# Transformer layer: causal ALiBi attention and gated feed-forward, with layer normalisation

A Trainium2 kernel in raw Bass, and a series of changes to it. Each change is traced through the code, then its result is given.

The kernel runs three phases: `project` builds Q, K (as three bf16 parts) and V, `attention` computes causal softmax attention in two passes per loop iteration, and `ffn` applies the output projection, normalisations and the gated layers. In `attention`, `plan` gives PE and VectorE one common list of ring entries: units compute block maxima through the two slots of `max_psum`, and a turn transposes the negated maxima of a query block. GpSimd sends those maxima into two extra rows of `Qs` with `send_max`, PE then forms score tiles, ScalarE exponentiates them into `probs`, and PE weighs V into `y_psum`. ScalarE copies the sums to `acc`, VectorE and GpSimd normalise them, and ScalarE stores the result. Semaphores with running counts order the engines and the reuse of each slot.

## The inputs

The reference program's inputs, by name, type and shape:

~~~text
L0_attn_x: float32 [1, 4096, 256]
L0_attn_W_attn: float32 [256, 768]
L0_attn_b_attn: float32 [768]
L0_attn_W_proj: float32 [256, 256]
L0_attn_b_proj: float32 [256]
L0_ffn_w1_w: float32 [1024, 256]
L0_ffn_w1_s: float32 [1024]
L0_ffn_w2_w: float32 [1024, 256]
L0_ffn_w2_s: float32 [1024]
L0_ffn_h1_w: float32 [1024, 1024]
L0_ffn_h1_s: float32 [1024]
L0_ffn_h2_w: float32 [1024, 1024]
L0_ffn_h2_s: float32 [1024]
L0_ffn_w3_w: float32 [256, 1024]
L0_ffn_w3_s: float32 [256]
~~~

## The kernel

This version passes the check below. Parts that the changes do not touch are left out, as marked.

~~~python
from contextlib import ExitStack
import concourse.bass as bass
from concourse import mybir
ALU = mybir.AluOpType
ACT = mybir.ActivationFunctionType
F32 = mybir.dt.float32
F32R = mybir.dt.float32r
I32 = mybir.dt.int32
BF16 = mybir.dt.bfloat16
U16 = mybir.dt.uint16
AX_X = mybir.AxisListType.X
P = 128
TB = 512
DMA = 16
EPS = 1e-5
Q_PART = (0, 0, 1, 0, 2, 1)
K_PART = (0, 1, 0, 2, 0, 1)
ALIBI = 4
PROJECT_AFTER = (0, 3)
TRANSPOSE_AFTER = (1, 1)
BEYOND_F32R = 0xFFF
def project(nc, dram, T, C, H):
    NT = T // TB
    KC = C // P
    MQK = 2 * C // P
    SUB = TB // P
    D = C // H
    G = H // 4
    SCALE = float(D) ** -0.5
    assert NT % 2 == 0 and 2 * D == 32
    with ExitStack() as ctx:
        def sb(name, shape, dt):
            return ctx.enter_context(nc.sbuf_tensor(name, shape, dt))
        def sem(name):
            return ctx.enter_context(nc.semaphore(name))
# ... lines 36 to 44 left out
        qk_psum = ctx.enter_context(nc.psum_tensor("qk_psum", [P, MQK, TB], F32))
        v_psum = ctx.enter_context(nc.psum_tensor("v_psum", [P, SUB // 2, 2, C], F32))
# ... lines 47 to 61 left out
        def _(sp):
            sp.dma_start(w_qkv[:], dram["w_attn"].rearrange("(k p) n -> p k n", p=P)).then_inc(w_loaded, DMA)
            sp.dma_start(b_qk[:], dram["b_qk"]).then_inc(w_loaded, DMA)
            sp.dma_start(b_v[:], dram["b_v"]).then_inc(w_loaded, DMA)
            for stored in (*parts_stored, *v_stored):
                sp.sem_inc(stored, 1)
            part_dst = dram["parts"].rearrange("c (m p) (n t) -> n m p c t", p=P, t=TB)
            v_dst = dram["v_ones"].rearrange("g p (n s) e -> n g p s e", s=SUB)
            with sp.Fori(0, NT // 2) as i:
                for u in range(2):
                    for m in range(MQK):
                        sp.wait_ge(parts_ready, 2 * MQK * i + MQK * u + m + 3)
                        sp.sem_inc(waits_passed, 1)
                        sp.dma_start(part_dst[2 * i + u, m], parts[:, m]).then_inc(parts_stored[m], DMA)
                    sp.wait_ge(v_sb_ready, 2 * i + u + 2)
                    sp.sem_inc(waits_passed, 1)
                    for g in range(G):
                        sp.dma_start(v_dst[2 * i + u, g],
                                     v_ones[:, u, :, g].rearrange("p s j c d -> p s (j c d)")
                                     ).then_inc(v_stored[u], DMA)
            for m in range(MQK):
                sp.wait_ge(parts_stored[m], DMA * NT + 1)
            for u in range(2):
                sp.wait_ge(v_stored[u], DMA * G * NT // 2 + 1)
        @block.tensor
        def _(pe):
            pe.sem_inc(v_ready, 2)
            pe.wait_ge(w_loaded, 3 * DMA)
            with pe.Fori(0, NT // 2) as i:
                for u in range(2):
                    pe.wait_ge(x_loaded[u], DMA * i + DMA)
                    for m in range(MQK):
                        pe.wait_ge(full_ready, 2 * MQK * i + MQK * u + m + 1)
                        for k in range(KC):
                            mm = nc.tensor.matmul(qk_psum[:, m, :], w_qkv[:, k, m * P:(m + 1) * P],
                                                  xT[:, u, k, :], start=k == 0, stop=k == KC - 1)
                        mm.then_inc(qk_ready, 1)
                    pe.wait_ge(v_sb_ready, 2 * i + u + 1)
                    for s in range(SUB):
                        for k in range(KC):
                            mm = nc.tensor.matmul(v_psum[:, s // 2, s % 2, :], xT[:, u, k, s * P:(s + 1) * P],
                                                  w_qkv[:, k, 2 * C:3 * C], start=k == 0, stop=k == KC - 1)
                    mm.then_inc(v_ready, 1)
        @block.scalar
        def _(act):
            act.sem_inc(full_ready, MQK)
            act.wait_ge(bias_ready, 1)
            with act.Fori(0, NT // 2) as i:
                for u in range(2):
                    for m in range(MQK):
                        n = MQK * u + m
                        scale = SCALE if m < MQK // 2 else 1.0
                        act.wait_ge(qk_ready, 2 * MQK * i + n + 1)
                        act.wait_ge(parts_ready, 2 * MQK * i + n + 1)
                        act.wait_ge(parts_stored[m], 2 * DMA * i + DMA * u + 1)
                        nc.scalar.activation(full[:, m % 2], qk_psum[:, m, :], ACT.Identity,
                                             bias=b_qk_scaled[:, m:m + 1], scale=scale)
                        nc.scalar.activation(parts[:, m, 0], qk_psum[:, m, :], ACT.Identity,
                                             bias=b_qk_scaled[:, m:m + 1], scale=scale).then_inc(full_ready, 1)
        @block.vector
        def _(dve):
            dve.sem_inc(parts_ready, 2)
            dve.sem_inc(v_sb_ready, 1)
            nc.vector.memset(v_ones[:], 1.0).then_inc(ones_ready, 1)
            dve.wait_ge(w_loaded, 3 * DMA)
            h = MQK // 2
            nc.vector.tensor_scalar_mul(b_qk_scaled[:, 0:h], b_qk[:, 0:h], SCALE)
            nc.vector.tensor_copy(b_qk_scaled[:, h:MQK], b_qk[:, h:MQK]).then_inc(bias_ready, 1)
            dve.wait_ge(ones_ready, 1)
            with dve.Fori(0, NT // 2) as i:
                for u in range(2):
                    for m in range(MQK):
                        n = MQK * u + m
                        dve.wait_ge(full_ready, 2 * MQK * i + n + 1 + MQK)
                        nc.vector.tensor_sub(rest[:, m % 2], full[:, m % 2], parts[:, m, 0]).then_inc(step_done, 1)
                        dve.wait_ge(step_done, 4 * MQK * i + 2 * n + 1)
                        nc.vector.tensor_copy(parts[:, m, 1], rest[:, m % 2]).then_inc(step_done, 1)
                        dve.wait_ge(step_done, 4 * MQK * i + 2 * n + 2)
                        nc.vector.tensor_sub(parts[:, m, 2], rest[:, m % 2], parts[:, m, 1]).then_inc(parts_ready, 1)
                    dve.wait_ge(v_ready, 2 * i + u + 3)
                    dve.wait_ge(v_stored[u], DMA * G * i + 1)
                    for s in range(SUB):
                        add = nc.vector.tensor_add(
                            v_ones[:, u, s, :, :, 0, :].rearrange("p g j d -> p (g j) d"),
                            v_psum[:, s // 2, s % 2, :].rearrange("p (h d) -> p h d", d=D),
                            b_v[:].rearrange("p (h d) -> p h d", d=D))
                    add.then_inc(v_sb_ready, 1)
        @block.gpsimd
        def _(pool):
            x_src = dram["xT"].rearrange("(k p) (n t) -> n p k t", p=P, t=TB)
            with pool.Fori(0, NT // 2) as i:
                for u in range(2):
                    pool.wait_ge(v_ready, 2 * i + u + 1)
                    pool.sem_inc(waits_passed, 1)
                    pool.dma_start(xT[:, u], x_src[2 * i + u]).then_inc(x_loaded[u], DMA)
def plan(NT, SUB):
    LEAD = 3
    steps = [(p, tb, s) for p in range(2) for tb in range(NT) for s in range(SUB * (tb + 1))]
    first_step = [n for n, (_, _, s) in enumerate(steps) if s == 0] + [len(steps)]
    chunks = [-(-SUB * (tb + 1) // 8) for tb in range(NT)]
    ring, unit_left = [], []
    late = []
    for p in range(2):
        for tb in range(NT):
            for c in range(chunks[tb]):
                for u in range(SUB):
                    blocks = min(8, SUB * tb + u + 1 - 8 * c)
                    heads = 4 if blocks <= 2 else 2 if blocks <= 4 else 1
                    for j in range(0, 4, heads):
                        if late and late[0][0] == len(ring):
                            ring.append(("turn", late.pop(0)[1]))
                        last = (c, u, j + heads) == (chunks[tb] - 1, SUB - 1, 4)
                        ring.append(("unit", (p, tb, u, j, heads, c, blocks, last)))
            late.append((len(ring) + 3, NT * p + tb))
    ring.append(("turn", late.pop(0)[1]))
    keys = [0]
    for kind, what in ring:
        keys.append(keys[-1] + (what[4] * what[6] if kind == "unit" else 0))
    due = [(4 * (first_step[k] - LEAD), ring.index(("turn", k)) + 1) for k in range(2 * NT)]
    ring_at, r, done = [], 0, 0.0
    for quarter in range(4 * len(steps)):
        start = r
        r = max([r] + [entries for at, entries in due if at <= quarter])
        ahead = [(keys[entries] - max(done, keys[start])) / (at - quarter) for at, entries in due if at > quarter]
        done = max(done, keys[r]) + max(ahead, default=0.0)
        while r < len(ring) and keys[r + 1] <= done + 1e-6:
            r += 1
        ring_at.append(range(start, r))
    if len(ring) % 2:
        ring.append(("none", 0))
        ring_at[-1] = range(ring_at[-1].start, len(ring))
    assert ring_at[-1].stop == len(ring)
    return steps, first_step, chunks, ring, ring_at
def attention(nc, dram, T, C, H, F, seen_bits, w_early, early_loaded):
    NT = T // TB
    NB = T // P
    SUB = TB // P
    D = C // H
    G = H // 4
    QK_ROWS = ALIBI + len(Q_PART) * D
    ROWS = QK_ROWS + 2
    steps, first_step, chunks, ring, ring_at = plan(NT, SUB)
    NSTEP, NTILE, NRING, NTB = len(steps), 4 * len(steps), len(ring), 2 * NT
    SLOTS = 3
    PSLOTS = 12
    LAG = 2
    assert NTILE % SLOTS == 0 and NTILE % PSLOTS == 0 and NRING % 2 == 0 and ROWS <= P
    with ExitStack() as ctx:
        def sb(name, shape, dt):
            return ctx.enter_context(nc.sbuf_tensor(name, shape, dt))
        def ps(name, shape, dt):
            return ctx.enter_context(nc.psum_tensor(name, shape, dt))
        def sem(name):
            return ctx.enter_context(nc.semaphore(name))
        Qs = sb("Qs", [P, NT, 4, TB], BF16)
        Ks = sb("Ks", [P, 2, NT, 4, TB], BF16)
        Vs = sb("Vs", [P, NB, 4, 2 * D], F32)
        probs = sb("probs", [P, PSLOTS, TB], F32)
        future = sb("future", [P, P], BF16)
        ident = sb("ident", [P, P], BF16)
        chunk_max = sb("chunk_max", [P, NT, 4, SUB, chunks[-1]], F32)
        row_max = sb("row_max", [P, NT, 4, SUB], F32)
        neg_parts = sb("neg_parts", [P, NT, 2, 4, SUB], BF16)
        neg_rows = sb("neg_rows", [32, NT, P], BF16)
        acc = sb("acc", [P, 2, TB], F32)
        minus_one = sb("minus_one", [P, TB], F32)
        recip_y = sb("recip_y", [P, TB], F32)
        sums_y = sb("sums_y", [P, 2, TB], F32)
        y_out = sb("y_out", [P, 2, TB], F32)
        w_stage = sb("w_stage", [P, F], F32)
        max_psum = ps("max_psum", [P, 2, 2 * TB], F32)
        score_psum = ps("score_psum", [P, SLOTS, TB], F32)
        y_psum = ps("y_psum", [P, TB], F32)
        const_loaded = sem("const_loaded")
        q_loaded = [sem(f"q_loaded_{c}") for c in range(NT)]
        k_loaded = [[sem(f"k_loaded_{p}_{c}") for c in range(NT)] for p in range(2)]
        v_loaded = [sem(f"v_loaded_{c}") for c in range(NT)]
        ring_ready = sem("ring_ready")
        ring_free = sem("ring_free")
        small_done = sem("small_done")
        neg_ready = sem("neg_ready")
        neg_rows_ready = sem("neg_rows_ready")
        max_loaded = sem("max_loaded")
        scores_ready = sem("scores_ready")
        exp_done = sem("exp_done")
        pv_done = sem("pv_done")
        acc_copied = sem("acc_copied")
        norm_ready = sem("norm_ready")
        recip_ready = sem("recip_ready")
        y_ready = sem("y_ready")
        y_stored = [sem("y_stored_0"), sem("y_stored_1")]
        seen_step = sem("seen_step")
        chunk_loaded = sem("chunk_loaded")
        chunk_stored = sem("chunk_stored")
        waits_passed = sem("waits_passed")
        block = ctx.enter_context(nc.Block())
        def load_q(sp, g, c):
            sp.dma_start(Qs[0:ALIBI, c], dram["alibi_q"].rearrange("(g j) r (n t) -> g n r j t", j=4, t=TB)[g, c]
                         ).then_inc(q_loaded[c], DMA)
            for n, part in enumerate(Q_PART):
                src = dram["parts"][part].rearrange("(a g j d) (n t) -> a g n d j t", a=2, j=4, d=D, t=TB)
                sp.dma_start(Qs[ALIBI + n * D:ALIBI + (n + 1) * D, c], src[0, g, c]).then_inc(q_loaded[c], DMA)
        def load_k(sp, g, p, c):
            for n, part in enumerate(K_PART):
                src = dram["parts"][part].rearrange("(a g j d) (n t) -> a g n d j t", a=2, j=4, d=D, t=TB)
                sp.dma_start(Ks[ALIBI + n * D:ALIBI + (n + 1) * D, p, c], src[1, g, c]).then_inc(k_loaded[p][c], DMA)
        def load_v(sp, g, c):
            sp.dma_start(Vs[:, SUB * c:SUB * (c + 1)].rearrange("p s j e -> p s (j e)"),
                         dram["v_ones"][g, :, SUB * c:SUB * (c + 1), :]).then_inc(v_loaded[c], DMA)
        Q_DMAS, K_DMAS = 1 + len(Q_PART), len(K_PART)
        CONST_DMAS = 2 + 4 * 2 * 2
        CHUNKS = dram["ffn_w"].shape[0] // (G // 2)
        quiet = [k for k in range(NTB) if k % NT >= 2][:CHUNKS]
        assert len(quiet) == CHUNKS and CHUNKS * (G // 2) == dram["ffn_w"].shape[0]
        @block.sync
        def _(sp):
            sp.dma_start(ident[:], dram["ident"]).then_inc(const_loaded, DMA)
            sp.dma_start(future[:], dram["future"]).then_inc(const_loaded, DMA)
            for p in range(2):
                for j in range(4):
                    sp.dma_start(Ks[0:ALIBI, p, :, j], dram["alibi_k"].rearrange("r (n t) -> r n t", t=TB)
                                 ).then_inc(const_loaded, DMA)
                    sp.dma_start(Ks[QK_ROWS:ROWS, p, :, j], dram["alibi_k"][2:4].rearrange("r (n t) -> r n t", t=TB)
                                 ).then_inc(const_loaded, DMA)
            for c in range(NT):
                load_q(sp, 0, c)
                load_k(sp, 0, 0, c)
                load_v(sp, 0, c)
            for c in range(NT):
                load_k(sp, 1, 1, c)
            def next_q(i, p, g):
                for c in range(NT):
                    sp.wait_ge(scores_ready, NTILE * i + 4 * first_step[NT * p + c + 1])
                    load_q(sp, g, c)
            def next_v(i, p, g):
                for c in range(NT):
                    n = first_step[NT * p + NT - 1] + SUB * (c + 1)
                    sp.wait_ge(pv_done, NSTEP * i + n + PSLOTS // 4)
                    load_v(sp, g, c)
            with sp.Fori(0, G // 2 - 1) as i:
                next_q(i, 0, 2 * i + 1)
                next_v(i, 0, 2 * i + 1)
                for c in range(NT):
                    load_k(sp, 2 * i + 2, 0, c)
                next_q(i, 1, 2 * i + 2)
                next_v(i, 1, 2 * i + 2)
                for c in range(NT):
                    load_k(sp, 2 * i + 3, 1, c)
            next_q(G // 2 - 1, 0, G - 1)
            next_v(G // 2 - 1, 0, G - 1)
            sp.wait_ge(chunk_stored, DMA * dram["ffn_w"].shape[0])
            sp.dma_start(w_early[:], dram["ffn_w_copy"][0:w_early.shape[1]].rearrange("n p f -> p n f")
                         ).then_inc(early_loaded, DMA)
        @block.tensor
        def _(pe):
            pe.sem_inc(pv_done, PSLOTS // 4)
            pe.wait_ge(const_loaded, CONST_DMAS * DMA)
            def ring_entry(i, r):
                kind, what = ring[r]
                pe.wait_ge(ring_free, NRING * i + r + 1)
                if kind == "turn":
                    pe.wait_ge(neg_ready, NTB * i + what + 1)
                    nc.tensor.transpose(max_psum[0:32, r % 2, 0:P // 2].bitcast(BF16),
                                        neg_parts[:, what % NT].rearrange("p c h u -> p (c h u)"), ident[:]
                                        ).then_inc(ring_ready, 1)
                    return
                if kind == "none":
                    nc.tensor.matmul(max_psum[:, r % 2, 0:P], ident[:], ident[:], start=True, stop=True
                                     ).then_inc(ring_ready, 1)
                    return
                p, tb, u, first, heads, c, blocks, _ = what
                if (u, first, c) == (0, 0, 0):
                    pe.wait_ge(q_loaded[tb], Q_DMAS * DMA * (2 * i + p + 1))
                    pe.wait_ge(k_loaded[p][tb], K_DMAS * DMA * (i + 1))
                for h in range(heads):
                    q_block = Qs[0:QK_ROWS, tb, first + h, u * P:(u + 1) * P]
                    for b in range(0, blocks, SUB):
                        w = min(SUB, blocks - b) * P
                        diag = 8 * c + b + w // P == SUB * tb + u + 1
                        at = h * (8 // heads) * P + b * P
                        mm = nc.tensor.matmul(max_psum[:, r % 2, at:at + w], q_block,
                                              Ks[0:QK_ROWS, p, (8 * c + b) // SUB, first + h, 0:w],
                                              start=True, stop=not diag)
                        if diag:
                            mm = nc.tensor.matmul(max_psum[:, r % 2, at + w - P:at + w], ident[:], future[:],
                                                  start=False, stop=True)
                mm.then_inc(ring_ready, 1)
            def score_tile(i, n, j):
                p, tb, s = steps[n]
                skip = max(0, s - SUB * tb) * P
                e = 4 * n + j
                out = score_psum[:, e % SLOTS, 0:TB - skip]
# ... lines 354 to 360 left out
            def weigh(i, n):
                p, tb, s = steps[n]
                skip = max(0, s - SUB * tb) * P
                if s == 0:
                    pe.wait_ge(acc_copied, NTB * i + NT * p + tb + 1)
                if s == SUB * tb:
                    pe.wait_ge(v_loaded[tb], DMA * (2 * i + p + 1))
# ... lines 368 to 373 left out
            with pe.Fori(0, G // 2) as i:
                for n in range(NSTEP):
                    p, tb, s = steps[n]
                    for j in range(4):
                        if s == 0 and j == 0:
                            if n == 0:
                                for r in ring_at[0]:
                                    ring_entry(i, r)
                            pe.wait_ge(max_loaded, 2 * DMA * (NTB * i + NT * p + tb + 1))
                        score_tile(i, n, j)
                        if j == 1 and n >= LAG:
                            weigh(i, n - LAG)
                        if n or j:
                            for r in ring_at[4 * n + j]:
                                ring_entry(i, r)
                for n in range(NSTEP - LAG, NSTEP):
                    weigh(i, n)
        @block.scalar
        def _(act):
            act.sem_inc(exp_done, SLOTS)
            act.sem_inc(acc_copied, 1)
            for b in range(2):
                act.sem_inc(y_stored[b], 1)
            y_dst = dram["yT"].rearrange("g p (n t) -> g n p t", t=TB)
            def store_y(i, k):
                act.wait_ge(y_ready, NTB * i + k + 3)
                act.dma_start(y_dst[2 * i + k // NT, k % NT], y_out[:, k % 2]).then_inc(y_stored[k % 2], DMA)
            def take_sums(i, k):
                act.wait_ge(pv_done, NSTEP * i + first_step[k + 1] + PSLOTS // 4)
                act.wait_ge(y_ready, NTB * i + k + 1)
                nc.scalar.activation(acc[:, k % 2], y_psum[:], ACT.Copy).then_inc(acc_copied, 1)
                if k >= 2:
                    store_y(i, k - 2)
            with act.Fori(0, G // 2) as i:
                for n in range(NSTEP):
                    p, tb, s = steps[n]
                    skip = max(0, s - SUB * tb) * P
                    act.wait_ge(pv_done, NSTEP * i + n + 1)
                    for j in range(4):
                        e = 4 * n + j
                        act.wait_ge(scores_ready, NTILE * i + e + 1)
                        nc.scalar.activation(probs[:, e % PSLOTS, 0:TB - skip], score_psum[:, e % SLOTS, 0:TB - skip],
                                             ACT.Exp).then_inc(exp_done, 1)
                        if s == LAG - 1 and n >= LAG and j == 2:
                            take_sums(i, NT * p + tb - 1)
                take_sums(i, NTB - 1)
                store_y(i, NTB - 2)
                store_y(i, NTB - 1)
            for b in range(2):
                act.wait_ge(y_stored[b], DMA * NT * (G // 2) + 1)
        @block.vector
        def _(dve):
            dve.sem_inc(ring_free, 2)
            def reduce_entry(i, r):
                kind, what = ring[r]
                dve.wait_ge(ring_ready, NRING * i + r + 1)
                if kind == "turn":
                    nc.vector.tensor_copy(neg_rows[:, what % NT], max_psum[0:32, r % 2, 0:P // 2].bitcast(BF16)
                                          ).then_inc(neg_rows_ready, 1)
                    dve.wait_ge(neg_rows_ready, NTB * i + what + 1)
                    dve.sem_inc(ring_free, 1)
                    return
                if kind == "none":
                    dve.sem_inc(ring_free, 1)
                    return
                p, tb, u, first, heads, c, blocks, last = what
                nc.vector.reduce_max(chunk_max[:, tb, first:first + heads, u, c],
                                     max_psum[:, r % 2].rearrange("p (h k) -> p h k", h=heads)[:, :, 0:blocks * P],
                                     AX_X).then_inc(ring_free, 1)
                if last:
                    small = 2 * (NTB * i + NT * p + tb)
                    dve.wait_ge(ring_free, NRING * i + r + 3)
                    nc.vector.reduce_max(row_max[:, tb], chunk_max[:, tb, :, :, 0:chunks[tb]], AX_X
                                         ).then_inc(small_done, 1)
                    dve.wait_ge(small_done, small + 1)
                    nc.vector.tensor_scalar_mul(neg_parts[:, tb, 0], row_max[:, tb], -1.0).then_inc(small_done, 1)
                    dve.wait_ge(small_done, small + 2)
                    nc.vector.scalar_tensor_tensor(out=neg_parts[:, tb, 1], in0=row_max[:, tb], scalar=-1.0,
                                                   in1=neg_parts[:, tb, 0], op0=ALU.mult, op1=ALU.subtract
                                                   ).then_inc(neg_ready, 1)
            def norm(i, k):
                dve.wait_ge(acc_copied, NTB * i + k + 2)
                dve.sem_inc(waits_passed, 1)
                nc.vector.stream_shuffle(sums_y[:, k % 2], acc[:, k % 2],
                                         [D + r % D for r in range(32)]).then_inc(norm_ready, 1)
            def see_chunk(i, n):
                at = CHUNKS * i + n
                dve.wait_ge(chunk_loaded, DMA * at + DMA)
                dve.wait_ge(seen_step, at + 1)
                nc.vector.tensor_tensor(seen_bits[:], seen_bits[:], w_stage[:].bitcast(I32), ALU.bitwise_or
                                        ).then_inc(seen_step, 1)
            nc.vector.memset(seen_bits[:], 0).then_inc(seen_step, 1)
            with dve.Fori(0, G // 2) as i:
                for n in range(NSTEP):
                    p, tb, s = steps[n]
                    for j in range(4):
                        for r in ring_at[4 * n + j]:
                            reduce_entry(i, r)
                    if s == LAG and n >= 4:
                        norm(i, NT * p + tb - 1)
                    if s == 6 and NT * p + tb in quiet:
                        see_chunk(i, quiet.index(NT * p + tb))
                norm(i, NTB - 1)
        @block.gpsimd
        def _(pool):
            pool.sem_inc(y_ready, 2)
            nc.gpsimd.memset(minus_one[:], -1.0).then_inc(recip_ready, 1)
            def send_max(i, k):
                pool.wait_ge(neg_rows_ready, NTB * i + k + 1)
                pool.sem_inc(waits_passed, 1)
                for part in range(2):
                    pool.dma_start(Qs[QK_ROWS + part:QK_ROWS + part + 1, k % NT].rearrange("p j t -> p (j t)"),
                                   neg_rows[16 * part:16 * part + 16, k % NT]).then_inc(max_loaded, DMA)
            def scale_y(i, k):
                pool.wait_ge(norm_ready, NTB * i + k + 1)
                pool.wait_ge(y_stored[k % 2], DMA * (NT * i + k // 2) + 1)
                pool.wait_ge(recip_ready, 2 * NTB * i + 2 * k + 1)
                nc.gpsimd.tensor_tensor(recip_y[:], sums_y[:, k % 2], minus_one[:], ALU.pow).then_inc(recip_ready, 1)
                pool.wait_ge(recip_ready, 2 * NTB * i + 2 * k + 2)
                nc.gpsimd.tensor_tensor(y_out[:, k % 2], acc[:, k % 2], recip_y[:], ALU.mult).then_inc(recip_ready, 1)
                pool.wait_ge(recip_ready, 2 * NTB * i + 2 * k + 3)
                pool.sem_inc(y_ready, 1)
            def see_chunk(i, n):
                at = CHUNKS * i + n
                pool.dma_start(w_stage[:], dram["ffn_w"][at]).then_inc(chunk_loaded, DMA)
                pool.wait_ge(chunk_loaded, DMA * at + DMA)
                pool.sem_inc(waits_passed, 1)
                pool.dma_start(dram["ffn_w_copy"][at], w_stage[:]).then_inc(chunk_stored, DMA)
                pool.wait_ge(seen_step, at + 2)
                pool.wait_ge(chunk_stored, DMA * at + DMA)
                pool.sem_inc(waits_passed, 1)
            with pool.Fori(0, G // 2) as i:
                send_max(i, 0)
                for k in range(1, NTB):
                    send_max(i, k)
                    scale_y(i, k - 1)
                    if k in quiet:
                        see_chunk(i, quiet.index(k))
                scale_y(i, NTB - 1)
def ffn(nc, dram, T, C, H, F, seen_bits, w_early, early_loaded):
    NT = T // TB
    SUB = TB // P
    BANKS = SUB // 2
    KC = C // P
    KF = F // P
    G = H // 4
    D = C // H
    SPLITS = 3 * KF
    HT = 4 * KF
    RING = 4
    assert 2 * C == TB and KF > RING
    with ExitStack() as ctx:
        def sb(name, shape, dt):
            return ctx.enter_context(nc.sbuf_tensor(name, shape, dt))
        def ps(name, shape, dt):
            return ctx.enter_context(nc.psum_tensor(name, shape, dt))
        def sem(name):
            return ctx.enter_context(nc.semaphore(name))
# ... lines 532 to 596 left out
        def _(sp):
            sp.sem_inc(out_stored, 1)
            y_src = dram["yT"].rearrange("g (j e) (n t) -> n g j e t", j=4, t=TB)
            x_src = dram["x"].rearrange("(n s p) c -> n p s c", s=SUB, p=P)
            dst = dram["out"].rearrange("(n s p) c -> n p s c", s=SUB, p=P)
            JD = 4 * D
            def load(t, first):
                if not first:
                    sp.wait_ge(proj_ready, BANKS * t)
                for g in range(G):
                    at = JD * g % P
                    sp.dma_start(yT[at:at + JD, JD * g // P], y_src[t, g, :, 0:D]).then_inc(y_loaded, DMA)
                if not first:
                    sp.wait_ge(z_ready, BANKS * t + 1)
                sp.dma_start(x[:], x_src[t]).then_inc(x_loaded, DMA)
            def store(t):
                sp.wait_ge(out_ready, SUB * t + SUB)
                sp.dma_start(dst[t], out_sb[:]).then_inc(out_stored, DMA)
            sp.dma_start(w_proj[:], dram["w_proj"].rearrange("(k p) n -> p k n", p=P)).then_inc(consts_loaded, DMA)
            load(0, True)
            sp.dma_start(b_proj[:], dram["b_proj"].rearrange("p (a c) -> p a c", a=2)).then_inc(consts_loaded, DMA)
            sp.dma_start(s5[:], dram["s5"].rearrange("p (a c) -> p a c", a=2)).then_inc(consts_loaded, DMA)
            sp.dma_start(ident[:], dram["ident_f"]).then_inc(consts_loaded, DMA)
            sp.dma_start(scales[:], dram["scales"]).then_inc(consts_loaded, DMA)
            for lay, loaded in enumerate((w3_loaded, w4_loaded)):
                for k in range(KF):
                    sp.dma_start(w_late[:, KF * lay + k], dram["ffn_w_copy"][3 * KC + KF * lay + k]).then_inc(loaded, DMA)
            load(1, False)
            with sp.Fori(1, NT - 1) as i:
                load(i + 1, False)
                store(i - 1)
            store(NT - 2)
            store(NT - 1)
            sp.wait_ge(out_stored, DMA * NT + 1)
        @block.gpsimd
        def _(pool):
            pool.wait_ge(early_loaded, DMA)
            nc.gpsimd.memset(minus_half[:], -0.5).then_inc(rstd_ready, 1)
            pool.wait_ge(rstd_ready, 1)
            def power(n):
                pool.wait_ge(var_ready, n + 1)
                nc.gpsimd.tensor_tensor(rstd[:], var_eps[:], minus_half[:], ALU.pow).then_inc(rstd_ready, 1)
            def keep(i):
                pool.wait_ge(x1_ready, SUB * i + SUB)
                pool.wait_ge(kept_used, i + 1)
                pool.sem_inc(waits_passed, 1)
                nc.gpsimd.tensor_copy(x1_kept[:], x1[:]).then_inc(kept_ready, 1)
            power(0)
            keep(0)
            power(1)
            with pool.Fori(1, NT - 1) as i:
                power(2 * i)
                keep(i)
                power(2 * i + 1)
            power(2 * NT - 2)
            keep(NT - 1)
            power(2 * NT - 1)
        @block.tensor
        def _(pe):
# ... lines 656 to 665 left out
            def transpose(t):
                for s in range(SUB):
                    pe.wait_ge(x1_ready, SUB * t + s + 1)
                    for k in range(KC):
                        mm = nc.tensor.transpose(turn_psum[:, k, s * P:(s + 1) * P], x1[:, s, k * P:(k + 1) * P], ident[:])
                mm.then_inc(turned, 1)
            def layers(i, last, exact):
                def weights(ap):
                    return ap.bitcast(F32R) if exact else ap
                def parts(hi, lo):
                    return enumerate((hi, lo) if exact else (hi.bitcast(F32), lo.bitcast(F32)))
                pe.wait_ge(x1T_ready, KC * i + KC)
                for m in range(KF):
                    if m >= 2:
                        pe.wait_ge(gated, KF * i + m + 1)
                    for t, w in enumerate((w1, w2)):
                        for k in range(KC):
                            for c, part in parts(x1T_hi[:, k], x1T_lo[:, k]):
                                mm = nc.tensor.matmul(hid_psum[:, (2 * m + t) % RING], weights(w[:, k, m * P:(m + 1) * P]),
                                                      part, start=(k, c) == (0, 0), stop=(k, c) == (KC - 1, 1))
                        mm.then_inc(hid_ready, 1)
                for lay, (w, loaded) in enumerate(((w3, w3_loaded), (w4, w4_loaded))):
                    pe.wait_ge(loaded, DMA * KF)
                    for m in range(KF):
                        before = SPLITS * i + KF * lay + m
                        if lay == 0 and m == 0:
                            pe.wait_ge(gated, KF * i + KF + 1)
                        elif lay == 1 or m >= RING:
# ... lines 694 to 700 left out
                        mm.then_inc(hid_ready, 1)
                        if not last and (lay, m) == PROJECT_AFTER:
                            project_out(i + 1, False)
                        if not last and (lay, m) == TRANSPOSE_AFTER:
                            transpose(i + 1)
                if not last:
                    pe.wait_ge(z_ready, BANKS * i + 2 * BANKS + 1)
                else:
                    pe.wait_ge(z2_ready, BANKS * i + 1)
                for s in range(SUB):
# ... lines 711 to 735 left out
        def _(act):
            act.wait_ge(consts_loaded, 5 * DMA)
            def split_x1T(t):
                act.wait_ge(turned, t + 1)
                for k in range(KC):
                    nc.scalar.activation(x1T_hi[:, k], turn_psum[:, k], ACT.Copy).then_inc(x1T_hi_ready, 1)
            def layers(i, last):
                def gate_hi(m):
                    act.wait_ge(gated, KF * i + m + 3)
                    nc.scalar.activation(hid_hi[:, 0, m], full[:, m % RING], ACT.Copy).then_inc(hi_ready, 1)
                for m in range(KF):
                    act.wait_ge(hid_ready, HT * i + 2 * m + 1)
                    act.wait_ge(gated, KF * i + m + 1)
                    nc.scalar.activation(gate[:, m % 2], hid_psum[:, (2 * m) % RING], ACT.Silu,
                                         scale=scales[:, 0, m:m + 1]).then_inc(gate_ready, 1)
                    if m >= 1:
                        gate_hi(m - 1)
                gate_hi(KF - 1)
                for lay in range(2):
                    for m in range(KF):
                        n = KF * (1 + lay) + m
                        act.wait_ge(hid_ready, HT * i + KF + n + 1)
                        act.wait_ge(lo_ready, SPLITS * i + n + 1)
                        nc.scalar.activation(full[:, m % RING], hid_psum[:, m % RING], ACT.Gelu,
                                             scale=scales[:, 2 + lay, m:m + 1])
                        nc.scalar.activation(hid_hi[:, 1 - lay, m], hid_psum[:, m % RING], ACT.Gelu,
                                             scale=scales[:, 2 + lay, m:m + 1]).then_inc(hi_ready, 1)
                        if not last and (lay, m) == TRANSPOSE_AFTER:
                            split_x1T(i + 1)
            split_x1T(0)
            with act.Fori(0, NT - 1) as i:
                layers(i, False)
            layers(NT - 1, True)
        @block.vector
        def _(dve):
# ... lines 771 to 784 left out
            def moments_of(n, src):
                for s in range(SUB):
                    nc.vector.bn_stats(stats[:, s], src[:, s]).then_inc(stat_step, 1)
                dve.wait_ge(stat_step, 2 * SUB * n + SUB)
                dve.sem_inc(waits_passed, 1)
                for s in range(SUB):
                    nc.vector.bn_aggr(moments[:, s], stats[:, s]).then_inc(stat_step, 1)
                dve.wait_ge(stat_step, 2 * SUB * n + 2 * SUB)
                nc.vector.tensor_scalar_add(var_eps[:], moments[:, :, 1], EPS).then_inc(var_ready, 1)
            def normalise(n, src, dst, ready):
                dve.wait_ge(rstd_ready, n + 2)
                for s in range(SUB):
                    nc.vector.tensor_scalar(dst[:, s], src[:, s], moments[:, s, 0:1], rstd[:, s:s + 1],
                                            ALU.subtract, ALU.mult).then_inc(ready, 1)
            def first_sum(t, n):
                dve.wait_ge(x_loaded, DMA * t + DMA)
# ... lines 801 to 818 left out
            def normalise_out(t, n):
                dve.wait_ge(out_stored, DMA * t + 1)
                normalise(n, z, out_sb, out_ready)
            def split_x1T(t):
                for k in range(KC):
                    dve.wait_ge(x1T_hi_ready, KC * t + k + 1)
                    nc.vector.tensor_sub(x1T_lo[:, k], turn_psum[:, k], x1T_hi[:, k].bitcast(F32)).then_inc(x1T_ready, 1)
            def layers(i, first, last):
                def split(n):
                    lay, m = n // KF, n % KF
                    dve.wait_ge(hi_ready, SPLITS * i + n + 1)
                    nc.vector.tensor_sub(hid_lo[:, lay % 2, m], full[:, m % RING], hid_hi[:, lay % 2, m].bitcast(F32)
                                         ).then_inc(lo_ready, 1)
                for m in range(KF):
# ... lines 833 to 835 left out
                    nc.vector.scalar_tensor_tensor(out=full[:, m % RING], in0=hid_psum[:, (2 * m + 1) % RING],
                                                   scalar=scales[:, 1, m:m + 1], in1=gate[:, m % 2],
                                                   op0=ALU.mult, op1=ALU.mult).then_inc(gated, 1)
                    if m >= 1:
                        split(m - 1)
# ... lines 841 to 871 left out
def build(nc, dram, T, C, H, F):
    with ExitStack() as ctx:
        seen_bits = ctx.enter_context(nc.sbuf_tensor("seen_bits", [P, F], I32))
        w_early = ctx.enter_context(nc.sbuf_tensor("w_early", [P, 3 * (C // P), F], F32))
        early_loaded = ctx.enter_context(nc.semaphore("early_loaded"))
        project(nc, dram, T, C, H)
        attention(nc, dram, T, C, H, F, seen_bits, w_early, early_loaded)
        ffn(nc, dram, T, C, H, F, seen_bits, w_early, early_loaded)
def kernel(**inputs):
# ... lines 881 to 885 left out
    T, C = x.shape
    H = 16
    F = inputs["L0_ffn_w1_w"].shape[0]
    w_attn = np.ascontiguousarray(inputs["L0_attn_W_attn"])
    b_attn = np.ascontiguousarray(inputs["L0_attn_b_attn"])
    def bf16_bits(a):
        return (np.ascontiguousarray(a, dtype=np.float32).view(np.uint32) >> 16).astype(np.uint16)
    def rows(v):
        return np.ascontiguousarray(np.broadcast_to(v, (128, v.shape[0])))
    def columns(v):
        return np.ascontiguousarray(np.asarray(v).reshape(-1, 128).T)
    def chunks(w):
        blocks = np.asarray(w).T.reshape(-1, 128, w.shape[0]).transpose(1, 0, 2)
        return blocks.reshape(128, -1, F).transpose(1, 0, 2)
# ... lines 900 to 904 left out
    arrays = {
# ... lines 906 to 911 left out
        "b_proj": rows(np.tile(np.asarray(inputs["L0_attn_b_proj"]), 2)),
        "ffn_w": np.concatenate([chunks(inputs[f"L0_ffn_{n}_w"]) for n in ("w1", "w2", "w3", "h1", "h2")]),
        "scales": np.ascontiguousarray(np.stack([columns(inputs[f"L0_ffn_{n}_s"]) for n in ("w1", "w2", "h1", "h2")], 1)),
        "s5": rows(np.tile(np.asarray(inputs["L0_ffn_w3_s"]), 2)),
# ... lines 916 to 923 left out
    for name, a in arrays.items():
        ap = nc.dram_tensor(name + "_dram", a.shape, _mybir.dt.from_np(a.dtype), kind="ExternalInput").ap()
        dram[name] = ap.bitcast(_mybir.dt.bfloat16) if a.dtype == np.uint16 else ap
    dram["parts"] = nc.dram_tensor("parts_dram", (3, 2 * C, T), _mybir.dt.bfloat16, kind="Internal").ap()
    dram["v_ones"] = nc.dram_tensor("v_ones_dram", (H // 4, 128, T // 128, 128), _mybir.dt.float32, kind="Internal").ap()
    dram["yT"] = nc.dram_tensor("yT_dram", (H // 4, 128, T), _mybir.dt.float32, kind="Internal").ap()
    dram["ffn_w_copy"] = nc.dram_tensor("ffn_w_copy_dram", arrays["ffn_w"].shape, _mybir.dt.float32, kind="Internal").ap()
    dram["out"] = nc.dram_tensor("out_dram", (T, C), _mybir.dt.float32, kind="ExternalOutput").ap()
# ... lines 932 to 935 left out
~~~

## The check

Each version is built for the chip and then run in the instruction-level simulator with its race detector on. The run must end, and the outputs must be finite and agree with the reference within bounds. A version can fail by a data race (a PSUM bank conflict among them), a semaphore race, a deadlock, NaN or inf, wrong values, a read of memory that it has not written, or a refusal by the build. The simulator fills memory that was never written with NaN and refuses most reads of bytes that still belong to an earlier tile.

## Change 1, to the kernel above

~~~diff
--- before.py
+++ after.py
@@ -224,9 +224,8 @@
         neg_parts = sb("neg_parts", [P, NT, 2, 4, SUB], BF16)
         neg_rows = sb("neg_rows", [32, NT, P], BF16)
         acc = sb("acc", [P, 2, TB], F32)
-        minus_one = sb("minus_one", [P, TB], F32)
-        recip_y = sb("recip_y", [P, TB], F32)
-        sums_y = sb("sums_y", [P, 2, TB], F32)
+        recip = sb("recip", [P, 2, TB], F32)
+        recip_y = sb("recip_y", [P, 2, TB], F32)
         y_out = sb("y_out", [P, 2, TB], F32)
         w_stage = sb("w_stage", [P, F], F32)
         max_psum = ps("max_psum", [P, 2, 2 * TB], F32)
@@ -246,8 +245,8 @@
         exp_done = sem("exp_done")
         pv_done = sem("pv_done")
         acc_copied = sem("acc_copied")
+        norm_step = sem("norm_step")
         norm_ready = sem("norm_ready")
-        recip_ready = sem("recip_ready")
         y_ready = sem("y_ready")
         y_stored = [sem("y_stored_0"), sem("y_stored_1")]
         seen_step = sem("seen_step")
@@ -451,10 +450,14 @@
                     nc.vector.scalar_tensor_tensor(out=neg_parts[:, tb, 1], in0=row_max[:, tb], scalar=-1.0,
                                                    in1=neg_parts[:, tb, 0], op0=ALU.mult, op1=ALU.subtract
                                                    ).then_inc(neg_ready, 1)
+            def invert(i, k, u):
+                dve.wait_ge(acc_copied, NTB * i + k + 2)
+                nc.vector.reciprocal(recip[:, k % 2, u * P:(u + 1) * P], acc[:, k % 2, u * P:(u + 1) * P]
+                                     ).then_inc(norm_step, 1)
             def norm(i, k):
-                dve.wait_ge(acc_copied, NTB * i + k + 2)
+                dve.wait_ge(norm_step, SUB * (NTB * i + k + 1))
                 dve.sem_inc(waits_passed, 1)
-                nc.vector.stream_shuffle(sums_y[:, k % 2], acc[:, k % 2],
+                nc.vector.stream_shuffle(recip_y[:, k % 2], recip[:, k % 2],
                                          [D + r % D for r in range(32)]).then_inc(norm_ready, 1)
             def see_chunk(i, n):
                 at = CHUNKS * i + n
@@ -469,15 +472,18 @@
                     for j in range(4):
                         for r in ring_at[4 * n + j]:
                             reduce_entry(i, r)
-                    if s == LAG and n >= 4:
-                        norm(i, NT * p + tb - 1)
+                        if s == LAG and n >= 4:
+                            invert(i, NT * p + tb - 1, j)
+                        if s == LAG + 1 and n >= 4 and j == 0:
+                            norm(i, NT * p + tb - 1)
                     if s == 6 and NT * p + tb in quiet:
                         see_chunk(i, quiet.index(NT * p + tb))
+                for u in range(SUB):
+                    invert(i, NTB - 1, u)
                 norm(i, NTB - 1)
         @block.gpsimd
         def _(pool):
             pool.sem_inc(y_ready, 2)
-            nc.gpsimd.memset(minus_one[:], -1.0).then_inc(recip_ready, 1)
             def send_max(i, k):
                 pool.wait_ge(neg_rows_ready, NTB * i + k + 1)
                 pool.sem_inc(waits_passed, 1)
@@ -487,12 +493,8 @@
             def scale_y(i, k):
                 pool.wait_ge(norm_ready, NTB * i + k + 1)
                 pool.wait_ge(y_stored[k % 2], DMA * (NT * i + k // 2) + 1)
-                pool.wait_ge(recip_ready, 2 * NTB * i + 2 * k + 1)
-                nc.gpsimd.tensor_tensor(recip_y[:], sums_y[:, k % 2], minus_one[:], ALU.pow).then_inc(recip_ready, 1)
-                pool.wait_ge(recip_ready, 2 * NTB * i + 2 * k + 2)
-                nc.gpsimd.tensor_tensor(y_out[:, k % 2], acc[:, k % 2], recip_y[:], ALU.mult).then_inc(recip_ready, 1)
-                pool.wait_ge(recip_ready, 2 * NTB * i + 2 * k + 3)
-                pool.sem_inc(y_ready, 1)
+                nc.gpsimd.tensor_tensor(y_out[:, k % 2], acc[:, k % 2], recip_y[:, k % 2], ALU.mult
+                                        ).then_inc(y_ready, 1)
             def see_chunk(i, n):
                 at = CHUNKS * i + n
                 pool.dma_start(w_stage[:], dram["ffn_w"][at]).then_inc(chunk_loaded, DMA)
~~~

The softmax reciprocal moves from a GpSimd power of -1 to VectorE: `invert` fills `recip` in column blocks, `norm` shuffles it into a two-slot `recip_y`, and `scale_y` keeps one multiply. Two things are to be checked: whether each `norm_step` wait covers every `invert` block that `norm` reads, and whether `recip` and `recip_y` slots are rewritten only after the readers of two blocks earlier have finished.

`invert` is called in step `s == LAG` for `j` = 0 to 3, so four calls write columns 0 to 511 of `recip[:, k % 2]` and add 4 to `norm_step`. `norm(i, k)` follows on the same queue in step 3 and waits for `SUB * (NTB * i + k + 1)`. Every block has at least four steps, so step 3 exists. The guard `n >= 4` skips only block 0, which has no predecessor in the iteration, and the last block is inverted after the loop. Blocks of `k + 1` are issued behind `norm(i, k)`, so only block k can complete the count.

`y_ready` starts at 2 and each multiply in `scale_y` adds 1. `take_sums(i, k)` waits for `NTB * i + k + 1`, which means the multiply of block k - 2 has finished with `acc` and `recip_y`. That multiply had waited for `norm_ready`, so the shuffle had finished with `recip`. `invert(i, k)` awaits `acc_copied` from `take_sums(i, k)`, and `norm(i, k)` awaits those inverts. Both slots are rewritten behind their last readers.

Verdict: it passes the check.

Result: the version passed the check.

## Change 2, on top of change 1

~~~diff
--- before.py
+++ after.py
@@ -155,7 +155,7 @@
                     pool.sem_inc(waits_passed, 1)
                     pool.dma_start(xT[:, u], x_src[2 * i + u]).then_inc(x_loaded[u], DMA)
 def plan(NT, SUB):
-    LEAD = 3
+    LEAD = 4
     steps = [(p, tb, s) for p in range(2) for tb in range(NT) for s in range(SUB * (tb + 1))]
     first_step = [n for n, (_, _, s) in enumerate(steps) if s == 0] + [len(steps)]
     chunks = [-(-SUB * (tb + 1) // 8) for tb in range(NT)]
@@ -174,17 +174,22 @@
                         ring.append(("unit", (p, tb, u, j, heads, c, blocks, last)))
             late.append((len(ring) + 3, NT * p + tb))
     ring.append(("turn", late.pop(0)[1]))
-    keys = [0]
+    work, time_of = [0.0], [0.0]
     for kind, what in ring:
-        keys.append(keys[-1] + (what[4] * what[6] if kind == "unit" else 0))
+        work.append(work[-1] + (65 + 133 * what[4] * what[6] + 600 * what[7] if kind == "unit" else 150))
+    for n, (_, tb, s) in enumerate(steps):
+        share = min(1.0, (SUB * (tb + 1) - s) / SUB)
+        for j in range(4):
+            time_of.append(time_of[-1] + share * (216 + (936 if j == 1 else 0)))
     due = [(4 * (first_step[k] - LEAD), ring.index(("turn", k)) + 1) for k in range(2 * NT)]
     ring_at, r, done = [], 0, 0.0
     for quarter in range(4 * len(steps)):
         start = r
         r = max([r] + [entries for at, entries in due if at <= quarter])
-        ahead = [(keys[entries] - max(done, keys[start])) / (at - quarter) for at, entries in due if at > quarter]
-        done = max(done, keys[r]) + max(ahead, default=0.0)
-        while r < len(ring) and keys[r + 1] <= done + 1e-6:
+        ahead = [(work[entries] - max(done, work[start])) / (time_of[at] - time_of[quarter])
+                 for at, entries in due if at > quarter]
+        done = max(done, work[r]) + max(ahead, default=0.0) * (time_of[quarter + 1] - time_of[quarter])
+        while r < len(ring) and work[r + 1] <= done + 1e-3:
             r += 1
         ring_at.append(range(start, r))
     if len(ring) % 2:
~~~

`LEAD` rises from 3 to 4, and `plan` paces ring entries by estimated work and time instead of key counts per quarter. Two things are to be checked: whether every `q_loaded` wait in `ring_entry` depends only on score tiles issued earlier, and whether each `max_loaded` count awaited before `score_tile` can be reached only by the `send_max` transfers of that block and earlier ones.

A second-pass unit of `tb` awaits a reload that `next_q` issues after the first pass's tiles of `tb`. First-pass work per step time falls from block to block, so the nearest deadline sets the pace and second-pass units start only shortly before turn NT - 1, behind those tiles. Entries ahead of the first score tile belong to blocks 0 to 2, whose loads wait for no tile of this iteration. The first place holds.

`first_step[1]` is 4, so turn 1 has deadline 4 * (4 - 4) = 0. The ring holds six units, three more, turn 0 as entry 9, thirteen units, three units, then turn 1 as entry 26. At quarter 0 `r` is raised to 27, and PE issues all of `ring_at[0]` before its first `max_loaded` wait for 32. VectorE copies both turns, and GpSimd has no `scale_y` between `send_max(i, 0)` and `send_max(i, 1)`.

Four transfers can then add 64 while PE awaits 32. The Trainium skill's DMA page says a later transfer's engine completions can fill such a count before the earlier data lands. `score_tile` may start without block 0's maxima.

Verdict: it fails with a semaphore race.

Result: the version failed with a semaphore race.

~~~text
SemaphoreRace: Pool (I-19291) increments semaphore 157:max_loaded from 32 to 48 and is not ordered after PE (I-22774)'s wait for it >= 32, which can be met by Pool (I-19285) (incremented it to 16), Pool (I-19286) (incremented it to 32) and also by Pool (I-19286) (incremented it to 32) and this update: on hardware the wait may pass after either.
~~~

## Change 3, on top of change 1

~~~diff
--- before.py
+++ after.py
@@ -174,17 +174,22 @@
                         ring.append(("unit", (p, tb, u, j, heads, c, blocks, last)))
             late.append((len(ring) + 3, NT * p + tb))
     ring.append(("turn", late.pop(0)[1]))
-    keys = [0]
+    work, time_of = [0.0], [0.0]
     for kind, what in ring:
-        keys.append(keys[-1] + (what[4] * what[6] if kind == "unit" else 0))
+        work.append(work[-1] + (65 + 133 * what[4] * what[6] + 600 * what[7] if kind == "unit" else 150))
+    for n, (_, tb, s) in enumerate(steps):
+        share = min(1.0, (SUB * (tb + 1) - s) / SUB)
+        for j in range(4):
+            time_of.append(time_of[-1] + share * (216 + (936 if j == 1 else 0)))
     due = [(4 * (first_step[k] - LEAD), ring.index(("turn", k)) + 1) for k in range(2 * NT)]
     ring_at, r, done = [], 0, 0.0
     for quarter in range(4 * len(steps)):
         start = r
         r = max([r] + [entries for at, entries in due if at <= quarter])
-        ahead = [(keys[entries] - max(done, keys[start])) / (at - quarter) for at, entries in due if at > quarter]
-        done = max(done, keys[r]) + max(ahead, default=0.0)
-        while r < len(ring) and keys[r + 1] <= done + 1e-6:
+        ahead = [(work[entries] - max(done, work[start])) / (time_of[at] - time_of[quarter])
+                 for at, entries in due if at > quarter]
+        done = max(done, work[r]) + max(ahead, default=0.0) * (time_of[quarter + 1] - time_of[quarter])
+        while r < len(ring) and work[r + 1] <= done + 1e-3:
             r += 1
         ring_at.append(range(start, r))
     if len(ring) % 2:
~~~

`plan` paces ring entries by estimated VectorE work against estimated step time, in place of key counts per quarter; `LEAD` stays 3. Two things are to be checked: whether the second turn falls after the first `max_loaded` wait, so that `send_max` counts of two blocks cannot mix, and whether no ring entry awaits `q_loaded` data whose reload depends on later score tiles.

Turn 0 is ring entry 9 and turn 1 entry 26. At quarter 0 the deadline of -12 forces ten entries, `work[10]` = 8650. Turn 1 is due at 4, so `done` is 8650 + 25469 / 1800 * 216 = 11706, between `work[13]` = 11106 and `work[14]` = 11969. `ring_at[0]` holds entries 0 to 12, and turn 1 comes in quarter 3, behind PE's wait for 32. Later, `send_max(i, k + 1)` stands behind `scale_y(i, k - 1)`, which needs a `weigh` that PE calls in step `first_step[k] + 1`, after the wait of block k.

A second-pass unit of `tb` needs a reload issued after the first pass's tiles of `tb`. First-pass work per step time falls from block to block, so the nearest deadline sets the pace and turn NT - 1 comes just over three steps before its block. Only three second-pass units precede it, all of `tb` 0. By then every `tb` up to NT - 3 is scored. One steady pace then runs to the ring's end, and the last `tb` comes in second-pass steps. First-pass units use the previous iteration's reloads.

Verdict: it passes the check.

Result: the version passed the check.
